# A change to a kernel

A Trainium2 kernel in raw Bass. Each change is traced through the code before it is run; then its result is given, and at the end why.

## The inputs

From the reference program:

~~~python
kernel_name = 'mk_conv_preact_d2_conv_nchw192_r2_4ca40f'
~~~

The reference program's inputs, by name, type and shape:

~~~text
x: float32 [4, 96, 128, 128]
L0_conv_ln_w: float32 [96]
L0_conv_ln_b: float32 [96]
L0_conv_q_w: float32 [96, 96]
L0_conv_q_dw: float32 [96, 1, 3, 3]
L0_conv_kv_w: float32 [48, 96]
L0_conv_kv_dw: float32 [48, 1, 3, 3]
L0_conv_proj_w: float32 [96, 96]
L0_conv_temperature: float32 [8, 1, 1]
L1_conv_w1: float32 [96, 96, 1, 1]
L1_conv_w3: float32 [96, 96, 3, 3]
L1_conv_w5: float32 [96, 96, 5, 5]
L1_conv_wd: float32 [96, 96, 3, 3]
L1_conv_wf: float32 [96, 384, 1, 1]
~~~

## The kernel

This version passes the check below. Parts that the changes do not touch are left out, as marked.

~~~python
from contextlib import ExitStack
import concourse.bass as bass
from concourse import mybir
def build_program(nc, x, ln_w, ln_b, q_w, q_dw, kv_w, kv_dw, proj_w, temperature, w1, w3, w5, wd, wf, out):
    f32, f16, bf16, i32 = mybir.dt.float32, mybir.dt.float16, mybir.dt.bfloat16, mybir.dt.int32
    ALU = mybir.AluOpType
    ACT = mybir.ActivationFunctionType
    AX = mybir.AxisListType
    B, C, H, W = x.shape
    P = 128
    HEADS, GROUPS = 8, 32
    CG = C // GROUPS
    KV = kv_w.shape[0]
    KC = KV // 2
    HD = C // HEADS
    CO = C + KV
    QK = C + KC
    EPS = 1e-5
    BANK = 512
    AR = BANK // W
    AT = H // AR
# ... lines 22 to 30 left out
    LR = 8
    LS = H // LR
    XL = LR * W // BANK
# ... lines 34 to 51 left out
    PARTS = ((0, 2 * RW, PART), (PART, PART + 3 * RW, BLK))
# ... lines 53 to 67 left out
    with ctx:
        def sb(name, shape, dt=f32):
            return ctx.enter_context(nc.sbuf_tensor(name, shape, dt))
        START = 12
# ... lines 72 to 75 left out
        def plain_sem(name):
            return ctx.enter_context(nc.semaphore(name))
        X = sb("X", [C, H * W])
        WORK = CO * H
        region = sb("region", [P, 26478])
# ... lines 81 to 103 left out
        small = sb("small", [P, 48])
        nsums = sb("nsums", [C, 2 * AT])
        epsc = sb("epsc", [P, 2])
        amask = sb("amask", [C, KC])
        tsums = sb("tsums", [C, 3 * (AT // 4) + 2])
        ps = ctx.enter_context(nc.psum_tensor("ps", [P, 8, BANK], f32))
        pq = region[:, 0:2 * AR * CO].rearrange("p (i r c) -> p i r c", i=2, r=AR)
        y1 = work[0:C, 0:AD * BANK].rearrange("p (i n) -> p i n", i=AD)
        sq = [t.rearrange("p (r c) -> p r c", r=AR) for t in (region[:, 1152:1152 + AR * C], work[:, 2048:2048 + AR * C])]
        vr, sd, rr = (work[:, a:a + AD * AR].rearrange("p (i r) -> p i r", i=AD) for a in (2432, 2448, 2464))
        stage = [work[0:C, j * BANK:(j + 1) * BANK] for j in range(3)]
        stats = work[0:C, 6180:6180 + AT * 6].rearrange("p (t s) -> p t s", s=6)
        junk = region[0:C, 0:2 * BANK].bitcast(bf16)
# ... lines 117 to 121 left out
        VPAIRS = H // VR
        EARLY = 2
        KEPT = VPAIRS - EARLY
        vs = [t.rearrange("p (r c) -> p r c", r=VR) for t in
              [region[:, GROUPS_QK * SLOT + k * VR * VP:GROUPS_QK * SLOT + (k + 1) * VR * VP] for k in range(3)] +
              [work[:, AT * P + k * VR * VP:AT * P + (k + 1) * VR * VP] for k in range(3)]]
        S = [work[:, a:a + VR * QK // 2].bitcast(f16).rearrange("p (r c) -> p r c", r=VR) for a in (0, 1024, 1984, 2944)]
        strip_at = lambda k: S[0] if k == 0 else S[1 + (k - 1) % 3]
        assert len(vs) == KEPT and GROUPS_QK * SLOT + 3 * VR * VP <= Q_AT + QK * H
        VBANK = (1, 2, 1, 2, 4, 5, 6, 7)
        Qf = region[:, Q_AT:WORK_AT]
        RING = SLOTS * BLK
        ring = lambda k: region[:, k * RING // 2:(k + 1) * RING // 2].bitcast(f16).rearrange("p (s e) -> p s e", e=BLK)
# ... lines 135 to 141 left out
        assert OB_AT + UR * W == 26478
        f32at = lambda a, n: region[0:C, a:a + n]
        ob = f32at(OB_AT, UR * W)
# ... lines 145 to 147 left out
        assert LOWF_AT + 5 * BLK // 2 <= PLNF_AT and 5 * NPT * PC <= 5 * BLK // 2 and (YF + 5) * RW <= 5 * BLK // 2
        def buffers(u):
            nb = 5 if u == 0 else unit_blocks(u)
            low_at, pln_at, y2_at, cs_at = (LOWF_AT, PLNF_AT, Y2F_AT, CSF_AT) if u == 0 else (LOW_AT, PLN_AT, Y2_AT, CSUM_AT)
            low = region[0:C, low_at:low_at + nb * BLK // 2].bitcast(f16).rearrange("p (k e) -> p k e", e=BLK)
# ... lines 153 to 168 left out
        rawdw = Qf[:, 7392:7392 + 9 * CO].rearrange("p (m d) -> p m d", d=3)
        turned = Qf[:, 5000:5000 + 3 * CO]
# ... lines 171 to 173 left out
        wT = Qf[0:C, 9000:9000 + CO]
        wTs = Qf[0:C, 9150:9150 + CO]
        lnbb = Qf[0:C, 9300:9300 + P]
        res = Qf[:, 9500:9500 + 3 * 43].rearrange("p (k i) -> p k i", k=3)
        onesr = Qf[0:1, 9700:9700 + P]
        dwrow = Qf[0:1, 13000:13000 + 9 * CO]
        center = Qf[0:C, 9900:9900 + C]
        ones = Qf[0:C, 10000:10000 + P]
        sqfold = Qf[0:C, 10400:10400 + 5 * 5 * C].rearrange("p (y n) -> p y n", y=5)
        tapsum = Qf[:, 10200:10200 + QK]
# ... lines 184 to 190 stand in the diff
        MEANX, VARX, SAX, SBIX, MG2 = 23, 24, 27, 28, 29
        OSCS = ((OSC, 1.0), (OSC_MHALF, -0.5), (OSC_MSIXTH, -1.0 / 6), (OSC_SIXTH, 1.0 / 6), (OSC_THIRD, 1.0 / 3),
                (OSC_THIRDS, 2.0 / 3), (OSC_HALF, 0.5))
        def pair(name):
            return [sem(name + "0"), sem(name + "1")]
        s_w = plain_sem("weights_loaded")
        s_first = [plain_sem("first_rows_loaded%d" % k) for k in range(LS)]
# ... lines 198 to 200 left out
        s_pool0 = plain_sem("constants_made")
        s_pt = plain_sem("setup_products")
        s_dv = plain_sem("setup_vector_steps")
        s_fold = plain_sem("setup_scalar_steps")
        s_fmax = plain_sem("folded_weights_squared")
        s_V = plain_sem("depthwise_taps_turned")
        s_spread = plain_sem("depthwise_taps_spread")
        s_taps = plain_sem("depthwise_taps_copied")
        s_split = plain_sem("weight_split_steps")
# ... lines 210 to 219 left out
        s_pq = sem("scaled_tile")
# ... lines 221 to 227 left out
        s_vs = sem("value_strips")
        s_g = sem("gram_products")
        s_gb = sem("gram_second_part_copied")
        s_vt = sem("value_strips_turned")
        s_vc = sem("value_strips_copied")
# ... lines 233 to 238 stand in the diff
        s_nsh = sem("next_shift")
        s_y2 = sem("normed_rows")
        s_fp = sem("first_unit_rows_by_pool")
        s_pl0 = sem("first_unit_rows_by_vector")
        s_fix = sem("first_unit_mean_returned")
# ... lines 244 to 257 left out
        s_acc = sem("output_steps")
        s_res = sem("residual_added")
        s_pre = sem("last_unit_residual_added")
        s_out = sem("output_written")
        NPL, NH, NL, NCV, NACC = 8, 8, 4, 5, 11
        NFP, NPL0 = 13, 9
# ... lines 264 to 276 stand in the diff
        N_MEAN2 = N_MBLK + 3
        N_VG2, N_AFF2 = N_MEAN2 + 7, N_MEAN2 + 9
        NST, NPST = N_AFF2, 7
        block = ctx.enter_context(nc.Block())
        class Steps:
            def __init__(self, s, base=0):
                self.s, self.base, self.n = s, base, 0
            def done(self, ins):
                ins.then_inc(self.s, 1)
                self.n += 1
            def value(self):
                return self.base + self.n
        def place_groups(queue, signal, dst, low, at, m, k, part):
            x, z, end = PARTS[part]
            last = z - x
            queue.dma_start(dst[64:96, :, x:z - 2], low[64:96, :, x + 2:z]).then_inc(signal, 16)
            queue.dma_start(lo[64:96, at:at + m, z:end], low[64:96, k:k + m, z:end]).then_inc(signal, 16)
            queue.dma_start(lo[96:P, at:at + m, z:end - 1], low[64:96, k:k + m, z + 1:end]).then_inc(signal, 16)
        def place_first(queue, b, part, tiles=True, groups=True):
            low = buffers(0)[1]
            x, end = PARTS[part][0], PARTS[part][2]
            signal = s_firstp[part]
            queue.wait_ge(s_l, b * UNITS * NL + 2 * part + 2 + START)
            if tiles:
                queue.dma_start(hi[C:P, 0:5, x:end], low[0:32, :, x:end]).then_inc(signal, 16)
                queue.dma_start(hi2[C:P, 0:5, x:end], low[32:64, :, x:end]).then_inc(signal, 16)
                queue.dma_start(lo[0:32, 0:5, x:end], low[64:96, :, x:end]).then_inc(s_firstlo[part], 16)
                queue.dma_start(lo[32:64, 0:5, x:end - 1], low[64:96, :, x + 1:end]).then_inc(s_firstlo[part], 16)
            if groups:
                place_groups(queue, s_firstlo[part], lo[:, 0:5], low, 0, BPU, 1, part)
        def copy_block(queue, i):
            at, to = 5 * i + BPU, 5 * (1 - i)
            for t, rows, x, end in ((hi, slice(0, P), 0, BLK), (hi2, slice(0, P), 0, BLK),
                                    (lo, slice(0, 64), 0, PART - 1), (lo, slice(0, 64), PART, BLK - 1),
                                    (lo, slice(64, 96), 0, 2 * RW - 2), (lo, slice(64, 96), PART, PART + 3 * RW - 2)):
                queue.dma_start(t[rows, to, x:end], t[rows, at, x:end]).then_inc(s_dup[i], 16)
        @block.sync
        def _(sync):
            loads = [
# ... lines 316 to 320 left out
                (dwrow[:, 9 * C:9 * CO], kv_dw.rearrange("(o c) u a b -> o (c u a b)", o=1)),
# ... lines 322 to 329 left out
            assert len(loads) == NLOADS
            for m in range(LS):
                sync.dma_start(X[:, m * LR * W:(m + 1) * LR * W],
                               x[0:1, :, m * LR:(m + 1) * LR, :].rearrange("o c h w -> (o c) (h w)")).then_inc(s_first[m], 16)
# ... lines 334 to 339 left out
            def place_weights():
# ... lines 341 to 352 left out
                assert len(places) == NPLACES
# ... lines 354 to 365 left out
            def write_out(b, u):
# ... lines 367 to 372 left out
                sync.dma_start(out[b:b + 1, :, rows, :].rearrange("o c h w -> (o c) (h w)"), ob[:, 0:r * W]).then_inc(s_out, 16)
# ... lines 374 to 399 left out
        def _(pool):
            n = [0]
            def link(ins):
                n[0] += 1
                ins.then_inc(s_pool0, 1)
                pool.wait_ge(s_pool0, n[0])
# ... lines 406 to 436 left out
            pool.wait_ge(s_dv, N_RES)
# ... lines 438 to 448 left out
            pool.wait_ge(s_dv, N_QKS)
            turning.done(pool.tensor_scalar(V[:, :, 0:3 * QK], V[:, :, 0:3 * QK], col(QKS, P), None, ALU.mult))
            assert turning.n == N_TURNED
            def split_weights():
# ... lines 453 to 456 left out
                pool.wait_ge(s_fold, N_COPIES + 6 + 5)
# ... lines 458 to 498 left out
            for b in range(B):
                def biased(t, i):
                    pool.wait_ge(s_pq, b * AT + t + 1 + START)
                    pool.tensor_tensor(Q[:, :, bass.ds(t * AR, AR)].rearrange("p c r -> p r c"), pq[:, i],
                                       cbias[:].unsqueeze(1).broadcast_to([P, AR, CO]), ALU.add).then_inc(s_q, 1)
# ... lines 504 to 511 left out
                def first_planes():
                    _, _, pln, yb, cs = buffers(0)
                    rows = X[:, 0:(4 * OR + OR) * W].rearrange("p (r j c) -> p r c j", j=HC, c=2)
                    taps = lambda t, c, count: rows[:, t + 1:t + 1 + 4 * OR, c] \
                        .rearrange("p (k t) j -> p k t j", t=OR)[:, :, 0:count]
                    slots = lambda x, end, c: pln[:, 1:5, x * RW:end * RW] \
                        .rearrange("p k (t c j) -> p k t c j", c=2, j=PC)[:, :, :, c, 1:1 + HC]
                    plane = lambda k, end, x: pln[:, k:end, x * RW:(x + 1) * RW]
                    twice = f32at(Y2F_AT + YF * RW, 4 * RW).rearrange("p (k e) -> p k e", k=4)
                    def done(n):
                        pool.wait_ge(s_fp, b * NFP + n + START)
                    def take(dst, a, d):
                        pool.tensor_tensor(dst, a, d, ALU.subtract).then_inc(s_fp, 1)
# ... lines 525 to 530 left out
                    done(3)
                    take(twice, plane(1, 5, 4), plane(1, 5, 3))
                    done(5)
                    take(plane(1, 5, 3), twice, plane(1, 5, 3))
                    for n in (8, 10):
                        for c in range(2):
                            take(slots(4, 5, c)[:, :, 0], slots(4, 5, c)[:, :, 0], taps(1, c, 1)[:, :, 0])
                        done(n)
# ... lines 539 to 542 left out
                def residual(u, r):
                    pool.wait_ge(s_acc, (b * UNITS + u + 1) * NACC + START)
                    pool.tensor_tensor(ob[:, 0:r * W], ob[:, 0:r * W], X[:, bass.ds(u * UR * W, r * W)], ALU.add).then_inc(s_res, 1)
                def differences(u, whole, half):
# ... lines 547 to 553 left out
                    pool.tensor_tensor(pln[:, :, (3 + half) * RW:(4 + half) * RW], at(2 + half), at(1 + half), ALU.subtract) \
# ... lines 555 to 571 left out
        def _(pe):
            setup = Steps(s_pt)
            mm, tr = nc.tensor.matmul, nc.tensor.transpose
            idc = ident[0:C, 0:C]
            pe.wait_ge(s_w, NLOADS * 16)
            pe.wait_ge(s_pool0, NPOOL)
            for k in range(3):
                mm(ps[:, 5 + k, 0:3 * CO], onesr, dwrow[:, 3 * CO * k:3 * CO * (k + 1)], start=True, stop=True).then_inc(s_spread, 1)
            setup.done(tr(ps[0:C, 0, 0:C], qw, idc))
            setup.done(tr(ps[0:C, 0, C:CO], kvw, ident[0:KV, 0:KV]))
# ... lines 582 to 591 stand in the diff
                    pe.wait_ge(s_taps, 3)
                if t == 20:
                    pe.wait_ge(s_fold, 1)
                dy, dx = divmod(t, 5)
                terms = [(k5[:, :, t], 2)]
                if 1 <= dy <= 3 and 1 <= dx <= 3:
                    terms.append((k3[:, :, (dy - 1) * 3 + dx - 1], 1))
                if dy % 2 == 0 and dx % 2 == 0:
                    terms.append((kd[:, :, dy // 2 * 3 + dx // 2], 3))
                if t == TAPS // 2:
                    terms.append((raw1, 0))
                for m, (w, br) in enumerate(terms):
                    last = mm(ps[0:C, (4 + t // 5) % 8, t % 5 * C:(t % 5 + 1) * C], w, wfT[:, br, :],
# ... lines 605 to 613 stand in the diff
            def group_mean(st, moment, ready, bank):
# ... lines 615 to 629 stand in the diff
                        pe.wait_ge(s_acc, (b * UNITS - 1) * NACC + (5, 9, 8, 0)[i] + START)
                        pe.wait_ge(s_y1, n + 1 + START)
                        pe.wait_ge(s_pq, n + 1 - AD + START)
                        for r in range(AR):
                            last = mm(ps[:, 2 * i + r // 2, r % 2 * 256:r % 2 * 256 + NP], y1[:, i, r * W:(r + 1) * W],
                                      proj[:], start=True, stop=True)
                        last.then_inc(s_pa, 1)
                pe.wait_ge(s_pq, b * AT + AT - AD + 1 + START)
                keep_warm(0, 16)
                def depthwise(k2, lows):
                    for i in range(2):
# ... lines 641 to 646 left out
                        for c in range(DC):
# ... lines 648 to 650 left out
                            o = ps[:, 4 + 2 * i + c // 3, c % 3 * H:(c % 3 + 1) * H]
                            src = Q[:, bass.ds((k2 * 2 + i) * DC + c, 1), :].rearrange("p o h -> p (o h)")
                            mm(o, T[:, i, 3 * c + 1, 0:W], src, start=True, stop=False)
                            mm(o[:, 1:H], T[:, i, 3 * c, 0:W], src[:, 0:H - 1], start=False, stop=False)
                            last = mm(o[:, 0:H - 1], T[:, i, 3 * c + 2, 0:W], src[:, 1:H], start=False, stop=True)
# ... lines 656 to 661 left out
                def turned_values(first, count):
                    for k in range(first, first + count):
# ... lines 664 to 671 left out
                def gram(k):
                    pe.wait_ge(s_S, b * VPAIRS + k + 1 + START)
                    for r in range(VR):
                        last = mm(ps[0:QK, 0, 0:2 * QK].rearrange("p (g e) -> p g e", g=GROUPS_QK),
# ... lines 676 to 679 left out
                group_mean(st, MEANX, sv + N_MEANN, 3)
                pe.wait_ge(s_qkl, (b + 1) * 2 * GROUPS_QK + START)
                for k in range(VPAIRS):
                    gram(k)
                    if k == VPAIRS // 2 - 1:
                        group_mean(st, VG, sv + N_VGN, 3)
# ... lines 686 to 689 left out
                st.done(mm(ps[0:C, 3, 0:KC], att[C:QK, 2 * P:2 * P + C], ident[C:QK, C:QK], start=True, stop=True))
                turned_values(EARLY + 1, 2)
                pe.wait_ge(s_st, sv + N_RNK + START)
                st.done(mm(ps[0:C, 0, 0:KC], att[C:QK, P:P + C], att[C:QK, P + C:P + QK], start=True, stop=True))
                turned_values(EARLY + 3, 2)
                pe.wait_ge(s_st, sv + N_ATT + START)
                st.done(mm(ps[:, 3, 0:C], att[0:C, 3 * P:4 * P], pT[:], start=True, stop=True))
# ... lines 697 to 699 left out
                for k in range(SETS):
                    if k == 1:
                        pe.wait_ge(s_vc, (b + 1) * VPAIRS + START)
                    for j in range(AR):
                        if k >= 2 and j % 2 == 0:
                            pe.wait_ge(s_x1, (b * SETS + k - 2) * 2 + j // 2 + 1 + START)
                        mm(ps[0:C, 4 * (k % 2) + j, :], mblk[VP * j:VP * (j + 1), :],
                           vT[VP * j:VP * (j + 1), k * BANK:(k + 1) * BANK], start=True, stop=True).then_inc(s_o, 1)
# ... lines 708 to 711 left out
                group_mean(st, VG, sv + N_VG2, 7)
                keep_warm(0, 22)
                def unit(u, i, k2, first, blocks, last_unit=False):
                    n = b * UNITS + u
                    at = 5 * i
                    for g, p in enumerate(POINTS):
                        bank = BANKS[2 if last_unit else i][g]
                        if g == 0:
                            if first:
# ... lines 721 to 738 left out
                        if first and g == 2:
                            pe.wait_ge(s_h, n * NH + 8 + START)
                            pe.wait_ge(s_firstp[1], (b + 1) * FIRSTP + START)
                        split, late = g == 0 or first and g == 2, []
                        for c, ck in enumerate((1, 2, 0)):
# ... lines 744 to 760 left out
                            if split and ck == 0:
                                if first:
# ... lines 763 to 765 left out
                                for at_, w, src in late:
                                    mm(at_, w, src, start=False, stop=True, skip_group_check=True)
                            for k, (w, src) in enumerate(steps):
# ... lines 769 to 771 left out
                                last = mm(o, w, src, start=k == 0, stop=k == len(steps) - 1, skip_group_check=split and ck > 0)
# ... lines 773 to 780 left out
                assert st.n == NPST
        @block.scalar
        def _(act):
            act.wait_ge(s_pool0, NPOOL)
            for k in range(3):
                act.wait_ge(s_spread, k + 1)
                act.activation(rawdw.rearrange("p m d -> p (m d)")[:, 3 * CO * k:3 * CO * (k + 1)], ps[:, 5 + k, 0:3 * CO],
                               ACT.Copy).then_inc(s_taps, 1)
            act.wait_ge(s_pt, 7)
# ... lines 790 to 810 stand in the diff
                act.wait_ge(s_l, b * UNITS * NL + START)
                act.wait_ge(s_xfirst, b * 2 * 16 + START)
                def normed(t, i):
                    act.wait_ge(s_pa, b * AT + t + 1 - AD + START)
                    act.activation(y1[:, i, :], X[:, bass.ds(t * BANK, BANK)], ACT.Identity,
                                   bias=col(SBIX), scale=col(SAX)).then_inc(s_y1, 1)
                def squares(t, i):
                    act.wait_ge(s_pa, b * AT + t + 1 + START)
                    act.wait_ge(s_vr, b * AT + t - 1 + START)
                    act.activation(sq[i % 2], ps[:, 2 * i:2 * i + 2, :].rearrange("p b (r c) -> p (b r) c", r=2)[:, :, CO:NP],
                                   ACT.Square, scale=float(C) ** -0.5).then_inc(s_sq, 1)
                def deviations(t, i):
                    act.wait_ge(s_vr, b * AT + t + 1 + START)
                    act.activation(sd[:, i, :], vr[:, i, :], ACT.Sqrt, bias=epsc[:, 0:1]).then_inc(s_sd, 1)
# ... lines 825 to 830 stand in the diff
                        squares(t4 * AD + i, i)
                        normed(t4 * AD + AD + i, i)
                        deviations(t4 * AD + i, i)
                with act.Fori(0, AT // AD - 2) as t4:
                    quad(t4)
                act.wait_ge(s_xlast, b * 16 + START)
# ... lines 837 to 840 left out
                if b < 1:
                    act.wait_ge(s_dv, N_WSC)
                    for k in range(5):
                        act.activation(folded[:, k], folded[:, k], ACT.Copy, scale=col(WSC)).then_inc(s_fold, 1)
                def evict(k2, i, values=False):
                    act.wait_ge(s_dw, b * DK + k2 * 2 + i + 1 + START)
                    if values:
                        act.activation(Q[:, bass.ds((k2 * 2 + i) * DC, DC), :].rearrange("p (k c) h -> p k (c h)", k=2),
                                       ps[:, 4 + 2 * i:6 + 2 * i, 0:3 * H], ACT.Copy).then_inc(s_qd, 1)
                        return
                    act.activation(HL[:, bass.ds(k2, 1), :, DC * i:DC * (i + 1)].rearrange("p o h (k c) -> p (o h) k c", k=2),
                                   ps[:, 4 + 2 * i:6 + 2 * i, 0:3 * H].rearrange("p k (c h) -> p h k c", c=3),
                                   ACT.Copy).then_inc(s_qd, 1)
                def next_sums(c, j, loads, first=False):
# ... lines 855 to 857 left out
                    total = act.activation(ps[0:C, 2 if j == 1 else 3, :], stage[j], ACT.Copy,
                                           accum_out=nsums[:, bass.ds(c, 1)])
                    if first:
                        total.then_inc(s_nsh, 1)
                        act.wait_ge(s_nsh, b * 2 + 1 + START)
                        act.activation(col(NSH), nsums[:, 0:1], ACT.Copy, scale=-1.0 / BANK).then_inc(s_nsh, 1)
                        act.wait_ge(s_nsh, b * 2 + 2 + START)
                    act.wait_ge(s_ns, b * AT + c + START)
                    act.activation(stage[j], stage[j], ACT.Square, bias=col(NSH),
                                   accum_out=nsums[:, bass.ds(AT + c, 1)]).then_inc(s_ns, 1)
                def pair_of(k2, count, first=False, values=False):
                    evict(k2, 0, values)
                    for j in range(count):
                        if j == 1:
                            evict(k2, 1, values)
                        next_sums(k2 * 3 + j, j, b * (11 if j < 2 else 10) + k2 + 1, first and j == 0)
# ... lines 874 to 882 left out
                def values(k):
                    if k >= KEPT:
                        act.wait_ge(s_vt, b * VPAIRS + k - KEPT + 1 + START)
                    act.activation(vs[k % KEPT][:, :, 0:KC].rearrange("p (r j) c -> p j r c", j=4),
                                   Q[:, QK:CO, k * VR:(k + 1) * VR].rearrange("p c (j r) -> p j r c", j=4),
                                   ACT.Copy).then_inc(s_vs, 1)
                def values_out(first, count):
                    for k in range(first, first + count):
                        act.wait_ge(s_vt, b * VPAIRS + k + 1 + START)
                        act.activation(vT[:, k * BANK:(k + 1) * BANK], ps[:, VBANK[k], :], ACT.Copy).then_inc(s_vc, 1)
                for k in range(KEPT):
                    values(k)
                deviation(N_PPRE + b * NPST + 2, 3)
# ... lines 896 to 900 left out
                act.activation(att[0:QK, 2 * P:2 * P + QK].rearrange("p (g e) -> p g e", e=GC),
                               ps[0:QK, 0, 0:2 * QK].rearrange("p (g e) -> p g e", e=2 * GC)[:, :, GC:], ACT.Copy).then_inc(s_gb, 1)
                act.wait_ge(s_st, sv + N_DIAG + START)
                act.activation(col(DIAG, QK), col(DIAG, QK), ACT.Sqrt).then_inc(s_sqrt, 1)
                act.activation(col(TMAX), epsc[0:C, 0:1], ACT.Exp)
                act.wait_ge(s_st, sv + N_NMX + START)
                act.activation(att[0:C, 2 * P + 32:2 * P + 32 + KC], att[0:C, 2 * P:2 * P + KC], ACT.Exp, bias=col(NMX),
                               accum_out=col(DEN)).then_inc(s_exp, 1)
                values_out(EARLY, KEPT)
                act.activation(col(SPARE), epsc[0:C, 0:1], ACT.Sqrt)
                def squared(k, half, parts, n):
                    width = 4 * BANK // parts
                    act.wait_ge(s_xs, b * (SETS + 2) + n + START)
                    act.activation(junk[:, 0:width], X[:, bass.ds(k * 4 * BANK + half * width, width)], ACT.Square,
                                   bias=col(MEAN), scale=-1.0, accum_out=tsums[:, bass.ds(2 * SETS + n, 1)]).then_inc(s_xs, 1)
# ... lines 916 to 927 left out
                act.activation(one, one, ACT.Identity, bias=col(MG2)).then_inc(s_fix, 1)
                deviation(N_PPRE + b * NPST + 7, 7, 1)
                def rows_normed(u, whole):
                    y2 = buffers(whole)[3]
                    r = YR if whole < UNITS - 1 else LASTR - 1
                    act.activation(y2[:, 0:r].rearrange("p r (c j) -> p r c j", c=2)[:, :, :, 1:1 + HC],
                                   X[:, bass.ds((u * UR + 1) * W, r * W)].rearrange("p (r j c) -> p r c j", j=HC, c=2),
                                   ACT.Identity, bias=col(SBI), scale=col(SA)).then_inc(s_y2, 1)
                def highs(u, i, whole, midway):
# ... lines 937 to 939 left out
                    def copied(part, done):
                        x, z, end = PARTS[part]
                        act.wait_ge(s_h, n * NH + done + START)
                        act.activation(hi2[0:C, a:e, x:z], hi[0:C, a:e, x:z], ACT.Copy).then_inc(s_h, 1)
                        act.activation(hi2[0:C, a:e, z:end], hi[0:C, a:e, z:end], ACT.Copy).then_inc(s_h, 1)
                    def plain(dst, part):
                        x, z, end = PARTS[part]
                        src = pln[:, :, 3 * RW:PLAIN] if part == 0 else pln[:, :, 0:3 * RW]
                        act.activation(dst[0:C, a:e, x:z], src, ACT.Copy, scale=1.0 if whole else col(SA)).then_inc(s_h, 1)
                    def sums(dst, part):
                        x, z, end = PARTS[part]
                        src = cs[part]
                        act.activation(dst[0:C, a:e, z:end], src, ACT.Copy, scale=1.0 if whole else col(SA)).then_inc(s_h, 1)
# ... lines 953 to 982 left out
                def first_point(u, i, blocks):
# ... lines 984 to 987 left out
                    act.activation(acc[:, 1, :, 0:blocks * HC],
                                   ps[0:C, bank:bank + 2, :].rearrange("p b n -> p (b n)")[:, 0:3 * KCOL]
                                   .rearrange("p (c n) -> p c n", c=3)[:, :, 0:blocks * HC],
                                   ACT.Copy, scale=col(OSC_MHALF)).then_inc(s_t1, 1)
# ... lines 992 to 1018 left out
                first_point(UNITS - 1, 0, LASTB)
        @block.vector
        def _(dve):
            v = nc.vector
            setup = Steps(s_dv)
            def link(steps, ins):
# ... lines 1025 to 1034 stand in the diff
            dve.wait_ge(s_pt, 7)
            link(setup, v.tensor_copy(wT, ps[0:C, 0, 0:CO]))
            link(setup, v.tensor_copy(wfT.rearrange("p b c -> p (b c)"), ps[0:C, 1, 0:4 * C]))
            link(setup, v.tensor_scalar(wTs, wT, col(LNW), None, ALU.mult))
            link(setup, v.tensor_scalar(lnbb, ident[0:C, :], 0.0, col(LNB), ALU.mult, ALU.add))
            link(setup, v.memset(ones, 1.0))
            link(setup, v.tensor_reduce(col(WMAX), wTs, AX.X, ALU.max, apply_absolute_value=True))
            assert setup.n == N_BOUND
            for k in range(3):
                link(setup, v.tensor_reduce(small[:, RES0 + k:RES0 + k + 1], res[:, k, :], AX.X, ALU.add))
            assert setup.n == N_RES
            statistics(3, 6)
            dve.wait_ge(s_taps, 3)
            link(setup, v.tensor_reduce(tapsum, rawdw[:, 0:3 * QK, :].rearrange("p (c m) d -> p c (m d)", m=3), AX.X, ALU.add,
                                        apply_absolute_value=True))
            link(setup, v.tensor_reduce(col(TMAX, P), tapsum, AX.X, ALU.max))
            dve.wait_ge(s_fold, N_COPIES)
            link(setup, v.tensor_reduce(col(BMAX, P), cbias[:], AX.X, ALU.max, apply_absolute_value=True))
            link(setup, v.scalar_tensor_tensor(col(BMAX, P), ps[:, 3, CO:CO + 1], 10.0, col(BMAX, P), ALU.mult, ALU.add))
            link(setup, v.tensor_scalar(col(BMAX, P), col(BMAX, P), col(TMAX, P), 1e-10, ALU.mult, ALU.max))
            link(setup, v.tensor_scalar(col(BMAX, P).bitcast(i32), col(BMAX, P).bitcast(i32), 0x7F800000, None, ALU.bitwise_and))
# ... lines 1056 to 1067 stand in the diff
                link(st, v.tensor_tensor(col(DEV), col(MEANX), col(MG), ALU.subtract))
                link(st, v.scalar_tensor_tensor(col(VG), col(DEV), col(DEV), col(var), ALU.mult, spread))
            def affine(st, root):
                dve.wait_ge(s_sqrt, root + START)
                link(st, v.reciprocal(col(SAX), col(RSTD)))
                link(st, v.scalar_tensor_tensor(col(SBIX), col(MG), -1.0, col(SAX), ALU.mult, ALU.mult))
            def moments(st, source, mean, shift):
                link(st, v.tensor_reduce(col(SUM), source, AX.X, ALU.add))
                link(st, v.tensor_scalar(col(SHIFT), col(SUM), -1.0 / (H * W) if shift == MEAN else 1.0 / (H * W), col(shift),
                                         ALU.mult, ALU.add))
                link(st, v.tensor_scalar(col(mean), col(SUM), 1.0 / (H * W), None, ALU.mult))
            def squares_of(st, source):
                link(st, v.tensor_reduce(col(SQ), source[:, AT:], AX.X, ALU.add))
# ... lines 1081 to 1092 stand in the diff
            link(setup, v.tensor_scalar(col(WSC), col(WSC), WTOP, None, ALU.mult))
            assert setup.n == N_WSC
            for at, factor in OSCS:
                link(setup, v.tensor_scalar(col(at), col(POW), factor / (WTOP * YSCALE), None, ALU.mult))
            link(setup, v.tensor_tensor(col(CLAMP, P), col(QKS, P), col(QKS, P), ALU.mult))
            link(setup, v.tensor_scalar(col(CLAMP, P), col(CLAMP, P), 1e-24, None, ALU.mult))
            for b in range(B):
                sv = N_PRE + b * NST
                st = Steps(s_st, sv + START)
                pst = N_PPRE + b * NPST
                def variances(t, i):
                    dve.wait_ge(s_sq, b * AT + t + 1 + START)
                    v.tensor_reduce(vr[:, i, :], sq[i % 2], AX.X, ALU.add).then_inc(s_vr, 1)
                def scaled(t, i, last=False):
# ... lines 1107 to 1110 left out
                    if last:
                        for r in range(AR):
                            step = v.scalar_tensor_tensor(Q[:, :, t * AR + r:t * AR + r + 1].rearrange("p c o -> p (c o)"),
                                                          ps[:, 2 * i + r // 2, r % 2 * 256:r % 2 * 256 + CO],
# ... lines 1115 to 1118 left out
                    v.tensor_tensor(pq[:, i % 2], ps[:, 2 * i:2 * i + 2, :].rearrange("p b (r c) -> p (b r) c", r=2)[:, :, 0:CO],
                                    rr[:, i, :].unsqueeze(2).broadcast_to([P, AR, CO]), ALU.mult).then_inc(s_pq, 1)
                link(st, v.tensor_copy(col(MEAN), col(MEANX)))
                assert st.n == N_KEPT
# ... lines 1123 to 1144 left out
                def low_parts(k2, i):
# ... lines 1146 to 1148 left out
                    v.tensor_tensor(part(GC), ps[:, 4 + 2 * i:6 + 2 * i, 0:3 * H].rearrange("p k (c h) -> p h k c", c=3), part(0),
                                    ALU.subtract).then_inc(s_qkl, 1)
# ... lines 1151 to 1166 left out
                moments(st, nsums[:, 0:AT], MEANX, NSH)
                assert st.n == N_MEANN
# ... lines 1169 to 1214 left out
                with dve.Fori(0, SETS // 2) as k2:
                    for k in range(2):
                        for j in range(2):
# ... lines 1218 to 1220 left out
                            v.scalar_tensor_tensor(xt, ps[0:C, 4 * k + 2 * j:4 * k + 2 * j + 2, :].rearrange("p t w -> p (t w)"),
                                                   1.0, xt, ALU.mult, ALU.add,
                                                   accum_out=tsums[:, bass.ds((k2 * 2 + k) * 2 + j, 1)]).then_inc(s_x1, 1)
# ... lines 1224 to 1227 left out
                def first_block_rows():
                    dve.wait_ge(s_fp, b * NFP + 4 + START)
                    v.tensor_scalar(yb.rearrange("p r (c j) -> p r c j", c=2)[:, 2:, :, 1:1 + HC],
                                    X[:, 0:OR * W].rearrange("p (r j c) -> p r c j", j=HC, c=2),
                                    col(MG), None, ALU.subtract).then_inc(s_pl0, 1)
                    first_done(1)
                    own = yb.rearrange("p r e -> p (r e)")
                    v.tensor_tensor(plane0(0, 3, 5), own[:, 2 * RW:4 * RW], own[:, RW:3 * RW], ALU.subtract).then_inc(s_pl0, 1)
# ... lines 1236 to 1246 left out
                def second_part_edge():
                    own = yb.rearrange("p r e -> p (r e)")
                    v.tensor_tensor(plane0(0, 0, 3), own[:, 2 * RW:], own[:, 0:3 * RW], ALU.subtract).then_inc(s_pl0, 1)
# ... lines 1250 to 1282 left out
                def planes(u, whole):
# ... lines 1284 to 1288 left out
                    done = lambda k: dve.wait_ge(s_pl, (later(b, u) - 1) * NPL + k + START)
# ... lines 1290 to 1296 left out
                    def wide(steps=1):
                        v.tensor_tensor(pln[:, :, 0:3 * RW], at(2, 3), at(0, 3), ALU.subtract).then_inc(s_pl, steps)
                    def narrow():
                        v.tensor_tensor(pln[:, :, 3 * RW:PLAIN], at(2, 2), at(1, 2), ALU.subtract).then_inc(s_pl, 1)
# ... lines 1301 to 1323 left out
                def lows(u, i, k2, whole, part=None):
# ... lines 1325 to 1334 left out
                    def low_of(x, end, src):
                        if whole == 0:
                            v.scalar_tensor_tensor(low[:, :, x:end], src, col(SA), hi[0:C, a:e, x:end],
                                                   ALU.mult, ALU.subtract).then_inc(s_l, 1)
                            return
                        v.tensor_tensor(low[:, :, x:end], src, hi[0:C, a:e, x:end], ALU.subtract).then_inc(s_l, 1)
                    def plain(part, high):
                        x, z, end = PARTS[part]
                        dve.wait_ge(s_h, n * NH + high + START)
                        low_of(x, z, pln[:, :, 3 * RW:PLAIN] if part == 0 else pln[:, :, 0:3 * RW])
                    def sums(part, high):
                        x, z, end = PARTS[part]
# ... lines 1347 to 1452 left out
~~~

## The check

Each version is built for the chip and then run in the instruction-level simulator with its race detector on. The run must end, and the outputs must be finite and agree with the reference within bounds. A version can fail by a data race, a semaphore race, a deadlock, NaN or inf, wrong values, a read of memory that it has not written, or a refusal by the build. The simulator fills memory that was never written with NaN and refuses most reads of bytes that still belong to an earlier tile. The race detector takes semaphore waits and drains, with what follows from them, as order. Queue order serves between TensorE's matmuls and transposes, except in the row-tile case below; on another engine it does not order a compute instruction's write after an earlier compute instruction's read, whatever the distance. It also counts as data races, when nothing orders them, two engines on one PSUM bank and 32-partition quadrant, reads included; two matmuls from different row tiles of one tiling mode into one bank and quadrant; and two Pool instructions in which different Q7 cores both read or both write the same 16 partitions, the cores being counted from each operand's start partition. A wait on an engine's compute instruction covers its earlier compute instructions. Most reads of SBUF or PSUM bytes last written under another tensor's name are refused, padding included.

## Change 1, to the kernel above

~~~diff
--- before.py
+++ after.py
@@ -184,7 +184,7 @@
         def col(i, n=C):
             return small[0:n, i:i + 1]
         LNW, LNB, TEMP, MEAN, VAR, MG, DEV, VG, RSTD, SA, SBI, AMAX, POW, WSC, OSC, DIAG, RN, NMX, DEN, RDEN, RES0 = range(21)
-        GMAX, FMAX = 25, 26
+        GMAX = 25
         SUM, SQ, SHIFT, SPARE, MEAN2, NSH = 31, 32, 33, 34, 35, 36
         OSC_MHALF, OSC_MSIXTH, OSC_SIXTH, OSC_THIRD, OSC_THIRDS, OSC_HALF = range(37, 43)
         QKS, CLAMP, WMAX, TMAX, BMAX = 43, 44, 45, 46, 47
@@ -233,6 +233,7 @@
         s_o = sem("attention_tile")
         s_x1 = sem("x1_tile")
         s_bn = sem("tile_statistics")
+        s_fsum = plain_sem("first_image_pieces_summed")
         s_xs = sem("x1_tile_sums")
         s_nl = [sem("next_rows_staged%d" % j) for j in range(3)]
         s_ns = sem("next_rows_summed")
@@ -264,13 +265,15 @@
         later = lambda b, u: b * (UNITS - 1) + u
         s_wt = plain_sem("weights_placed")
         NLOADS = 13
-        N_BOUND, N_RES, N_QKS, N_AMAX, N_WSC = 6, 9, 17, 19, 22
+        N_BOUND, N_RES, N_QKS, N_AMAX, N_WSC = 6, 9, 17, 22, 25
         N_COPIES = 4
         N_TURNED = 3 * (3 + 2) + 1
         N_SPLIT = 12 + NRT * 6 + 2
         NPOOL = 18
-        N_MEAN, N_VG, N_AFF = 1, 4, 6
-        N_PRE, N_PPRE = 6, 2
+        N_MEAN, N_VG, N_AFF = 3, 10, 12
+        N_PRE, N_PPRE = 12, 2
+        SUMMED = (6, 7, 8)
+        TAKEN = [m for m in range(LS) if m not in SUMMED]
         N_KEPT, N_MEANN, N_VGN, N_AFFN = 1, 4, 10, 12
         N_DIAG, N_RNK, N_NMX, N_ATT, N_MBLK = (N_AFFN + k for k in (3, 6, 11, 13, 14))
         SETS = AT // 4
@@ -582,10 +585,7 @@
             setup.done(tr(ps[0:C, 0, CO:NP], pw, idc))
             for k in range(4):
                 setup.done(tr(ps[0:C, 1, k * C:(k + 1) * C], rawf[:, k * C:(k + 1) * C], idc))
-            pe.wait_ge(s_dv, N_BOUND)
-            setup.done(mm(ps[0:C, 2, 0:CO], center, wTs, start=True, stop=True))
-            setup.done(mm(ps[:, 3, 0:CO], lnbb, wT, start=True, stop=True))
-            setup.done(mm(ps[:, 3, CO:CO + 1], ones, col(WMAX), start=True, stop=True))
+            pe.wait_ge(s_dv, 2)
             k3, k5, kd = (a.rearrange("m (c t) -> m c t", c=C) for a in (raw3, raw5, rawd))
             for t in range(TAPS):
                 if t == 5:
@@ -605,9 +605,11 @@
                               start=m == 0, stop=m == len(terms) - 1)
                 if t % 5 == 4:
                     setup.done(last)
-            pe.wait_ge(s_fmax, 5)
-            pe.wait_ge(s_fold, N_COPIES + 5)
-            setup.done(mm(ps[0:C, 2, 0:5], ones[:, 0:C], small[0:C, FMAX:FMAX + 5], start=True, stop=True))
+                if t == 4:
+                    pe.wait_ge(s_dv, N_BOUND)
+                    setup.done(mm(ps[0:C, 2, 0:CO], center, wTs, start=True, stop=True))
+                    setup.done(mm(ps[:, 3, 0:CO], lnbb, wT, start=True, stop=True))
+                    setup.done(mm(ps[:, 3, CO:CO + 1], ones, col(WMAX), start=True, stop=True))
             def keep_warm(bank, count):
                 for _ in range(count):
                     mm(ps[:, bank, 0:P], ident[:], ident[:], start=True, stop=True)
@@ -615,15 +617,21 @@
                 pe.wait_ge(s_st, ready + START)
                 st.done(mm(ps[0:C, bank, 0:1], gmean[:], col(moment), start=True, stop=True))
             st = Steps(s_pst)
-            keep_warm(0, 4)
-            group_mean(st, MEANX, N_MEAN, 7)
-            keep_warm(0, 2)
-            group_mean(st, VG, N_VG, 7)
+            pe.wait_ge(s_fold, N_COPIES)
+            keep_warm(2, 4)
+            group_mean(st, MEANX, N_MEAN, 1)
+            keep_warm(2, 2)
+            group_mean(st, VG, N_VG, 1)
+            pe.wait_ge(s_fmax, 5)
+            pe.wait_ge(s_fold, N_COPIES + 5)
+            setup.done(mm(ps[0:C, 2, 0:5], ones[:, 0:C], tsums[:, 6:11], start=True, stop=True))
             keep_warm(0, 6)
             assert st.n == N_PPRE
             for b in range(B):
                 st = Steps(s_pst, N_PPRE + b * NPST)
                 sv = N_PRE + b * NST
+                if b < 1:
+                    pe.wait_ge(s_dv, N_AMAX - 1)
                 with pe.Fori(0, AT // AD) as t4:
                     for i in range(AD):
                         n = b * AT + t4 * AD + i
@@ -790,21 +798,35 @@
             act.wait_ge(s_dv, 1)
             act.activation(pT[:], ps[0:C, 0, CO:NP], ACT.Copy).then_inc(s_fold, 1)
             act.activation(proj[:, CO:NP], center, ACT.Copy).then_inc(s_fold, 1)
-            act.wait_ge(s_pt, 10)
+            act.wait_ge(s_pt, 11)
             act.activation(proj[:, 0:CO], ps[0:C, 2, 0:CO], ACT.Copy).then_inc(s_fold, 1)
             act.activation(cbias[:], ps[:, 3, 0:CO], ACT.Copy).then_inc(s_fold, 1)
+            def summed(j):
+                piece = X[:, SUMMED[j] * LR * W:(SUMMED[j] + 1) * LR * W]
+                unused = region[0:C, 0:LR * W]
+                act.wait_ge(s_first[SUMMED[j]], 16)
+                if j:
+                    act.wait_ge(s_fsum, 2 * j + 1)
+                act.activation(unused, piece, ACT.Copy, accum_out=tsums[:, j:j + 1]).then_inc(s_fsum, 1)
+                if j == 0:
+                    act.wait_ge(s_fsum, 1)
+                    act.activation(col(NSH), tsums[:, 0:1], ACT.Copy, scale=-1.0 / (LR * W)).then_inc(s_fsum, 1)
+                act.wait_ge(s_fsum, 2 * j + 2)
+                act.activation(unused, piece, ACT.Square, bias=col(NSH), accum_out=tsums[:, 3 + j:4 + j]).then_inc(s_fsum, 1)
+            summed(0)
             for k in range(5):
-                act.wait_ge(s_pt, 11 + k)
+                if k in (2, 3):
+                    summed(k - 1)
+                act.wait_ge(s_pt, 11 + k if k else 8)
                 act.activation(folded[:, k], ps[0:C, (4 + k) % 8, 0:5 * C], ACT.Copy).then_inc(s_fold, 1)
                 act.activation(sqfold[:, k], ps[0:C, (4 + k) % 8, 0:5 * C], ACT.Square,
-                               accum_out=small[0:C, FMAX + k:FMAX + k + 1]).then_inc(s_fmax, 1)
-            act.wait_ge(s_dv, N_AMAX)
-            act.activation(col(GMAX), col(AMAX), ACT.Sqrt).then_inc(s_fold, 1)
+                               accum_out=tsums[:, 6 + k:7 + k]).then_inc(s_fmax, 1)
+            act.activation(col(SPARE), epsc[0:C, 0:1], ACT.Sqrt)
             def deviation(products, bank, scaled=0):
                 act.wait_ge(s_pst, products + START)
                 act.activation(col(RSTD), ps[0:C, bank, 0:1], ACT.Sqrt, bias=epsc[0:C, scaled:scaled + 1],
                                scale=(1.0, YSCALE ** -2)[scaled]).then_inc(s_sqrt, 1)
-            deviation(N_PPRE, 7)
+            deviation(N_PPRE, 1)
             for b in range(B):
                 sv = N_PRE + b * NST
                 act.wait_ge(s_st, sv + START)
@@ -825,6 +847,9 @@
                 with act.Fori(0, 1) as t4:
                     for i in range(AD):
                         normed(t4 * AD + i, i)
+                if b < 1:
+                    act.wait_ge(s_dv, N_AMAX)
+                    act.activation(col(GMAX), col(AMAX), ACT.Sqrt).then_inc(s_fold, 1)
                 act.wait_ge(s_x, b * (UNITS - 3) * 16 + START)
                 def quad(t4):
                     for i in range(AD):
@@ -1025,10 +1050,11 @@
                 steps.done(ins)
                 dve.wait_ge(steps.s, steps.value())
             def statistics(first, end):
-                for m in range(first, end):
+                for k in range(first, end):
+                    m = TAKEN[k]
                     dve.wait_ge(s_first[m], 16)
-                    for t in range(m * XL, m * XL + XL):
-                        v.bn_stats(stats[:, t, :], X[:, t * BANK:(t + 1) * BANK]).then_inc(s_bn, 1)
+                    for t in range(XL):
+                        v.bn_stats(stats[:, k * XL + t, :], X[:, (m * XL + t) * BANK:(m * XL + t + 1) * BANK]).then_inc(s_bn, 1)
             statistics(0, 3)
             dve.wait_ge(s_w, NLOADS * 16)
             dve.wait_ge(s_pool0, NPOOL)
@@ -1056,12 +1082,7 @@
             link(setup, v.reciprocal(col(QKS, P), col(BMAX, P)))
             link(setup, v.tensor_scalar(col(QKS, P), col(QKS, P), 16384.0, None, ALU.mult))
             assert setup.n == N_QKS
-            statistics(6, LS - 1)
-            dve.wait_ge(s_pt, 16)
-            link(setup, v.tensor_reduce(col(AMAX), ps[0:C, 2, 0:5], AX.X, ALU.add))
-            link(setup, v.tensor_scalar(col(AMAX), col(AMAX), 1e-30, None, ALU.max))
-            assert setup.n == N_AMAX
-            statistics(LS - 1, LS)
+            statistics(6, len(TAKEN))
             def spread_of(st, product, bank, var, spread):
                 dve.wait_ge(s_pst, product + START)
                 link(st, v.tensor_copy(col(MG), ps[0:C, bank, 0:1]))
@@ -1081,12 +1102,27 @@
                 link(st, v.tensor_scalar(col(VAR), col(SQ), 1.0 / (H * W), None, ALU.mult))
                 link(st, v.scalar_tensor_tensor(col(VAR), col(SHIFT), col(SHIFT), col(VAR), ALU.mult, ALU.subtract))
             st = Steps(s_st, START)
-            dve.wait_ge(s_bn, AT + START)
-            v.memset(col(MG), 0.0)
-            link(st, v.bn_aggr(small[0:C, MEANX:MEANX + 2], stats.rearrange("p t s -> p (t s)")))
-            spread_of(st, 1, 7, VARX, ALU.add)
+            share = len(TAKEN) / LS
+            dve.wait_ge(s_fsum, 2 * len(SUMMED) + 1)
+            link(setup, v.tensor_reduce(col(SUM), tsums[:, 0:3], AX.X, ALU.add))
+            link(setup, v.tensor_reduce(col(SQ), tsums[:, 3:6], AX.X, ALU.add))
+            link(setup, v.tensor_scalar(small[0:C, SUM:SUM + 2], small[0:C, SUM:SUM + 2], 1.0 / (H * W), None, ALU.mult))
+            dve.wait_ge(s_bn, len(TAKEN) * XL + START)
+            link(st, v.bn_aggr(small[0:C, MEANX:MEANX + 2], stats[:, 0:len(TAKEN) * XL].rearrange("p t s -> p (t s)")))
+            link(st, v.tensor_tensor(col(DEV), col(MEANX), col(NSH), ALU.add))
+            link(st, v.scalar_tensor_tensor(col(MEANX), col(MEANX), share, col(SUM), ALU.mult, ALU.add))
+            assert st.n == N_MEAN
+            link(st, v.scalar_tensor_tensor(col(VARX), col(DEV), col(DEV), col(VARX), ALU.mult, ALU.add))
+            link(st, v.scalar_tensor_tensor(col(VARX), col(VARX), share, col(SQ), ALU.mult, ALU.add))
+            link(st, v.tensor_tensor(col(SHIFT), col(MEANX), col(NSH), ALU.add))
+            link(st, v.scalar_tensor_tensor(col(VARX), col(SHIFT), col(SHIFT), col(VARX), ALU.mult, ALU.subtract))
+            spread_of(st, 1, 1, VARX, ALU.subtract)
             affine(st, 1)
             assert st.n == N_PRE
+            dve.wait_ge(s_pt, 16)
+            link(setup, v.tensor_reduce(col(AMAX), ps[0:C, 2, 0:5], AX.X, ALU.add))
+            link(setup, v.tensor_scalar(col(AMAX), col(AMAX), 1e-30, None, ALU.max))
+            assert setup.n == N_AMAX
             dve.wait_ge(s_fold, N_COPIES + 6)
             link(setup, v.tensor_scalar(col(POW).bitcast(i32), col(GMAX).bitcast(i32), 0x7F800000, None, ALU.bitwise_and))
             link(setup, v.reciprocal(col(WSC), col(POW)))
~~~

### Trace

1. The diff, in order.
   - `FMAX` is dropped.
   - `s_fsum` is added.
   - `N_AMAX` becomes 22, `N_WSC` 25, `N_MEAN` 3, `N_VG` 10, `N_AFF` and `N_PRE` 12. `SUMMED` and `TAKEN` are added.
   - PE: tap products wait for `s_dv` 2. The three bound products (banks 2, 3) move after t == 4. Warm-up uses bank 2, group means bank 1, and the fold maximum reads `tsums[:, 6:11]`. `s_dv` is awaited before the first loop.
   - ACT: `summed(j)` is added, `s_pt` waits are renumbered, fold sums go to `tsums`, and `GMAX` moves after the first `normed` calls.
   - DVE: `statistics` covers `TAKEN`, statistics are merged, and the AMAX steps move behind `affine`.

2. Shapes. `y1` rows of W become 128 output partitions, so W = 128, AR = 4. `VBANK` has 8 entries and three H columns fit a bank; H = 128 is consistent, giving AT = 32, LS = 16, XL = 2. `pq` ending at 1152 (`2 * AR * CO`) gives CO = 144, and `low[0:32]` into `hi[C:P]` gives C = 96. `TAKEN` has 13 entries; `share` is 13/16.

3. Does `s_dv` count out? The copies `wT`, `wfT` are 1, 2; `WMAX` is 6; residues 9; `QKS` ends at 17. Then SUM 18, SQ 19, scaling 20, AMAX reduce 21, max 22. The bitwise step, reciprocal and `WTOP` product give 25. These agree with the asserts.

4. Does `s_pt` count out? Transposes give 7, t == 4 gives 8, bound products 9, 10, 11, t = 9, 14, 19, 24 give 12 to 15, and the maximum gives 16. ACT waits for 11 before `proj` and `cbias`, for 8 at k = 0, then 12, 13, 14, 15. DVE waits for 16. Each wait names the right product.

5. Are the early tap products fed? They read the raw weights (after `s_w`) and `wfT`, which is DVE step 2; `pe.wait_ge(s_dv, 2)` gives it. t = 0..4 write bank 4, which the spread products do not use (5, 6, 7). Bank 5 waits for `s_taps` 3, and bank 0 at t == 20 for `s_fold` 1. That ACT copy itself follows `s_dv` 1, so both bank 0 readers are done.

6. Does warm-up in bank 2 meet ACT's read of `ps[0:C, 2, 0:CO]`? `pe.wait_ge(s_fold, N_COPIES)` asks for 4: `pT`, centre, `proj`, `cbias`. The bank 2 read is the third, so it has finished. The fold maximum follows on the PE queue, whose matmuls complete in order according to the Trainium skill on TensorE, and starts with `start=True`. `keep_warm(0, 6)` follows `s_fmax` 5 and `s_fold` 9, hence ACT's two reads of bank 0 at k = 4.

7. Bank 1. Its earlier transposes were read by DVE step 2. The mean product waits `s_st` 3. DVE reads it at step 8, and the VG product waits 10. ACT's `deviation(N_PPRE, 1)` reads after `s_pst` 2. The main loop writes bank 1 only after `s_y1`, posted by a later ACT instruction, and ACT had waited for `sv + START`. No two engines meet there.

8. Banks 2 and 3 in the main loop. DVE's AMAX reduce reads bank 2 at step 21. `N_AMAX - 1` = 21 is awaited by PE before the loop, so the read has ended; BMAX's bank 3 read at an earlier step is covered too. The off-by-one question closes: step 22 works only on `small`.

9. `s_fsum` by hand. j = 0: sum 1, wait 1, `NSH` 2, wait 2, square 3. j = 1: wait 3, sum 4, wait 4, square 5. j = 2: wait 5, sum 6, wait 6, square 7. DVE waits for 2 * 3 + 1 = 7. Every write of `unused` follows the preceding one by a wait, and the bias `NSH` is read only after count 2. That matters: the PSUM and VectorE rules aside, the code grants no same-engine visibility here without it.

10. Is `region[0:C, 0:1024]` free? Printed setup operands in `region` lie in `Qf` at `Q_AT` and above, `stats` in `work`; `pq` and the first `sq` fill 0..1536 below. `pq` is first written by DVE after `s_fsum` 7. The homes of `raw3`, `raw5`, `rawd` and the value of `Q_AT` are in left-out lines. Printed lines show no conflict.

11. `tsums` has 26 columns: 0..2 sums, 3..5 squares, 6..10 fold squares. All three groups are written by ACT under this name before DVE (`s_fsum` 7) and PE (`s_fmax` 5) read. Later DVE accumulations into columns 0..15 follow `s_pt` 16. Columns 26..30 of `small` lose the clash with `SAX`, `SBIX`.

12. `s_st` counts: aggregate 1, DEV 2, MEANX 3, VARX 4 and 5, SHIFT 6, VARX 7, MG 8, DEV 9, VG 10, affine 11, 12. All constants match. `s_bn` receives 26 increments and 26 is awaited; the stats slots are packed 0..25 and all written: (0,3), (3,6), (6,13).

13. Arithmetic. `NSH` = -m6. The taken part gives var + (mean + NSH)², times 13/16, plus SQ: the mean square about m6. VARX = SHIFT² minus that, i.e. minus the variance. `spread_of(..., ALU.subtract)` forms DEV² - VARX = DEV² + variance. The sign is right. MEANX = share * mean + SUM/(HW) is the full mean. The removed `memset(col(MG))` has no reader: MG is copied from PSUM first.

14. Is there a cycle? ACT waits for `s_dv` 22 after four `normed`, whose `s_pa` thresholds are at or below START. DVE's 22 needs `s_pt` 16; PE reaches it after both means, which need DVE steps 3 and 10 only. DVE's affine needs ACT's deviation, placed before. DVE then needs `s_fold` 10, the moved `GMAX`. PE's wait for 21 needs nothing from its own loop. The chain is acyclic. Scaling of `folded` still sits behind `N_WSC` after the first loop, and Pool's wait for 15 counts the same total.

15. Does later overwriting of `Q` hit setup data still in use? `ones` is read by the fold maximum and `sqfold` written before `s_fmax` 5. PE passes both before its first loop product, and Pool's `biased` follows `s_pq`, which follows that product. X pieces 6..8 reach DVE's ordering through ACT's `s_first` waits and `s_fsum` 7.

16. Weighing. No fault was found. The riskiest access is the main loop's bank 2 write against the delayed AMAX read, closed by `pe.wait_ge(s_dv, N_AMAX - 1)`; next is the scratch at the start of `region`, partly resting on left-out layout lines. The forecast is that the version passes.

Verdict before the run: it passes the check (chance of passing: 87 in 100).

### Result

The version passed the check. It also gave the right result on a Trainium2 chip.

## Why change 1 passed

A near version failed with a data race:

~~~text
PsumBankConflict: PSUM bank conflict (core 0): PE WRITE(ps) and the earlier DVE READ(ps) both use PSUM bank 2, partitions 0-31, and nothing orders them: the earlier instruction is DVE instruction #59 and engine PE is only synchronized with DVE instructions through #58.
Prior Instruction I-11363 : DVE TensorReduce wait:S[setup_products]>=16 out=[dt.float32@small_set+11:[[48, 96], [1, 1]]] in=[dt.float32@ps_set+1024:[[4096, 96], [1, 5]]] op=AluOpType.add axis=AxisListType.X  update:S[setup_vector_steps]++1
[cut]
~~~

From that version to this one:

~~~diff
--- before.py
+++ after.py
@@ -631,4 +631,6 @@
                 st = Steps(s_pst, N_PPRE + b * NPST)
                 sv = N_PRE + b * NST
+                if b < 1:
+                    pe.wait_ge(s_dv, N_AMAX - 1)
                 with pe.Fori(0, AT // AD) as t4:
                     for i in range(AD):
~~~

The delicate place is PSUM bank 2. The change moves `link(setup, v.tensor_reduce(col(AMAX), ps[0:C, 2, 0:5], AX.X, ALU.add))` behind `affine`. The first loop on PE writes `ps[:, 2 * i + r // 2, ...]`, which is bank 2 at i = 1. That product waits for `s_y1`. ACT posts it after `act.wait_ge(s_st, sv + START)`, so the wait reaches DVE only as far as the last `affine` step. The reduce is the next DVE instruction.

The near version lacks only `if b < 1:` and `pe.wait_ge(s_dv, N_AMAX - 1)`. Its message fits: PE's write meets the DVE `TensorReduce` #59 waiting for `setup_products` 16, while PE is synchronized only through #58. The route through ACT is read from the code; the message gives the two numbers.

`N_AMAX` is 22. The residue, scale and sum steps end at 20, the reduce is 21 and the max is 22, so the wait for 21 covers exactly the bank read. Step 22 touches only `small`.

The deciding rule, two engines unordered on one bank and quadrant, is in the message. The Trainium skill's PSUM page states the same hazard for the chip.

The trace in hindsight. The forecast was right. Step 8 decided it: the wait for 21 covers the reduce, and step 16 names that line as the one that closes the riskiest access. The near version's conflict confirms it. Recounted: `s_dv` 17, 20, 21, 22, 25; `s_pt` 7, 8, 11, 15, 16; `s_fold` 4, 9, 10, 15; `s_fsum` 7; `s_st` 3, 7, 10, 12; 13 pieces with 26 statistics. Step 10 rested on left-out lines for the homes of `raw3`, `raw5`, `rawd` and for `Q_AT`; the clean run settles that doubt for the simulator, and the chip run gave the right result.

To carry over. When a PSUM read is moved later on its engine, check that the next writer of that bank still waits for that read, and recount whether the awaited value includes it, since a chain of waits through a third engine may stop one instruction short.
